# A change to a kernel

A Trainium2 kernel in Tile. Each change is traced through the code before it is run; then its result is given, and at the end why.

## The inputs

From the reference program:

~~~python
kernel_name = 'mk_decoder_preln_d1_seqx_r4_2af991'
~~~

The reference program's inputs, by name, type and shape:

~~~text
x: float32 [4, 512, 512]
ctx_2048: float32 [4, 64, 512]
L0_attn_Wq: float32 [2048, 512]
L0_attn_Wk: float32 [2048, 512]
L0_attn_Wv: float32 [2048, 512]
L0_attn_Wa: float32 [16, 512]
L0_attn_Wb: float32 [16, 512]
L0_attn_Wg: float32 [2048, 512]
L0_attn_Wo: float32 [512, 2048]
L0_attn_cw_q: float32 [2048, 4]
L0_attn_cb_q: float32 [2048]
L0_attn_cw_k: float32 [2048, 4]
L0_attn_cb_k: float32 [2048]
L0_attn_cw_v: float32 [2048, 4]
L0_attn_cb_v: float32 [2048]
L0_attn_A_log: float32 [16]
L0_attn_dt_bias: float32 [16]
L0_attn_norm_w: float32 [2048]
L0_xattn_Wq: float32 [512, 512]
L0_xattn_bq: float32 [512]
L0_xattn_Wkv: float32 [512, 1024]
L0_xattn_bkv: float32 [1024]
L0_xattn_Wp: float32 [512, 512]
L0_xattn_bp: float32 [512]
L0_ffn_ln1_w: float32 [512]
L0_ffn_ln2_w: float32 [512]
L0_ffn_wq: float32 [512, 2048]
L0_ffn_wk: float32 [512, 512]
L0_ffn_wv: float32 [512, 512]
L0_ffn_wo: float32 [2048, 512]
L0_ffn_qnorm_w: float32 [2048]
L0_ffn_knorm_w: float32 [512]
L0_ffn_router_w: float32 [512, 8]
L0_ffn_router_bias: float32 [8]
L0_ffn_wg: float32 [8, 512, 256]
L0_ffn_wu: float32 [8, 512, 256]
L0_ffn_wd: float32 [8, 256, 512]
~~~

## The kernel

This version passes the check below. Parts that the changes do not touch are left out, as marked.

~~~python
import itertools
from contextlib import ExitStack
import numpy as np
import concourse.bass as bass
import concourse.tile as tile
from concourse import mybir
from concourse._compat import with_exitstack
F32 = mybir.dt.float32
BF16 = mybir.dt.bfloat16
AF = mybir.ActivationFunctionType
ALU = mybir.AluOpType
AX = mybir.AxisListType
PSUM = bass.MemoryType.PSUM
DRAM = bass.MemoryType.DRAM
P = 128
B, S, D = 4, 512, 512
NT = B * S // P
TB = S // P
KD = D // P
H1 = 16
HG = 2
NHG = H1 // HG
VD = H1 * P
M = 256
# ... lines 25 to 28 left out
NE, NI = 8, 256
MASKED = -3.0e38
C_UP, C_LO, C_ONE, C_ID4, C_INV, N_TAB_A = 0, 1, 2, 3, 7, 15
C_ID, C_CAUSAL, C_ROPE, C_RANK, C_BEFORE, C_ONES, C_LIST, N_TAB = 0, 1, 2, 6, 7, 8, 9, 12
def _tables():
# ... lines 34 to 36 left out
    ta[:, C_UP] = r <= c
    ta[:, C_LO] = r > c
    ta[:, C_ONE] = 1.0
# ... lines 40 to 43 left out
    ang = (np.arange(S, dtype=np.float32)[:, None] * inv[None, :]).astype(np.float32)
# ... lines 45 to 48 left out
    t[:, C_RANK, NE : 2 * NE] = np.arange(NE) * B * S
    t[:, C_RANK, 16 : 16 + NT] = c[:, :NT] * P + r
    t[:, C_RANK, 32:96] = np.arange(64)
    t[:, C_BEFORE] = r < c
    t[:, C_ONES] = 1.0
    n = NE * (B * S + P) // P
    rows = np.zeros((P, n, 2), np.float32)
    rows[:, :, 0] = B * S + (np.arange(P * n) % P).reshape(P, n)
    t[:, C_LIST:].reshape(P, -1)[:, : 2 * n] = rows.reshape(P, 2 * n)
# ... lines 58 to 61 left out
def decoder(ctx: ExitStack, tc: tile.TileContext, a: dict, out: bass.AP):
    nc = tc.nc
    x_t = a["x"].rearrange("(i p) d -> p i d", p=P)
    out_t = out.rearrange("(i p) d -> p i d", p=P)
    const = ctx.enter_context(tc.tile_pool(name="const", bufs=1))
    tab = const.tile([P, C_LIST, P], F32, name="tab")
    nc.scalar.dma_start(tab[:, C_ID, :], a["tables"][:, C_ID, :])
    ident = tab[:, C_ID, :]
# ... lines 70 to 78 left out
    def rsqrt(dst, src, pool, add=0.0, mul=1.0):
# ... lines 80 to 92 left out
        yield
        for i in range(n):
            nc.vector.tensor_scalar(dst[:, i, :], src[:, i, :], mv[:, i, 0:1], rs[:, i : i + 1], ALU.subtract, ALU.mult)
# ... lines 96 to 102 stand in the diff
        for n, stream in enumerate(streams):
            stream = list(stream)
            todo.append([stream[0][0], n, 0, stream])
        while todo:
            t = min(todo, key=lambda t: t[:2])
            _, length, g, kind = t[3][0]
            try:
                next(g)
                t[0] += length / steps[kind]
                t[2] += 1
            except StopIteration:
                steps[kind] = max(t[2], 1)
                t[2] = 0
                del t[3][0]
                if t[3]:
                    t[0] = max(t[0], t[3][0][0])
                else:
                    todo.remove(t)
    def idle(n):
        for _ in range(n):
            yield
    def run(*gs):
        for g in gs:
            for _ in g:
                pass
# ... lines 128 to 130 left out
    def turns(*gs):
        gs = [(g, n) for g, n in gs if g is not None]
        while gs:
            left = []
            for g, n in gs:
                if all(next(g, gs) is not gs for _ in range(n)):
                    left.append((g, n))
            gs = left
            yield
    dram = ctx.enter_context(tc.tile_pool(name="dram", bufs=1, space=DRAM))
    def rows(pool, n, src, w):
        t = pool.tile([P, w], F32, name=n, bufs=1)
        nc.sync.dma_start(t, row(a[src], [P, w]))
        return t
    def transposed(src, pool, name, bufs=2):
        kind, eye = (F32, ident) if src.dtype == F32 else (BF16, ident_i)
        tp = p_b.tile([P, KD, P], kind, name="pb")
        for kd in range(KD):
            nc.tensor.transpose(tp[:, kd, :], src[:, kd * P : (kd + 1) * P], eye)
        t = pool.tile([P, KD, P], kind, name=name, bufs=bufs)
        nc.scalar.copy(t, tp)
        return t
    def levels(dst, src, s, n, width, pool, by=1.0):
# ... lines 154 to 159 left out
            nc.vector.tensor_scalar(r[:, :n], r[:, :n], by, None, ALU.mult)
        nc.vector.tensor_tensor(v, v, along(r[:, :n], width), ALU.mult)
        nc.vector.tensor_scalar(src, src, MAGIC, MAGIC, ALU.add, ALU.subtract)
# ... lines 163 to 174 stand in the diff
        xn = wx.tile([P, D], F32, name="xn", bufs=1)
        yield from layernorm(xn.unsqueeze(1), xi.unsqueeze(1), wx)
        yield
        xT = transposed(xn, wx, "xT")
        yield
        pq = p_b.tile([P, D], F32, name="pb")
        for kd in range(KD):
            nc.tensor.matmul(pq, xT[:, kd, :], wq[:, kd, :], start=kd == 0, stop=kd == KD - 1)
        q = wx.tile([P, D], F32, name="xn", bufs=1)
        nc.vector.tensor_tensor(q, pq, bq, ALU.add)
        yield
        qi = wx.tile([P, D], BF16, name="x_qi", bufs=1)
        step = wx.tile([P, H2], F32, name="x_step")
# ... lines 188 to 197 stand in the diff
                for j in range(3):
# ... lines 199 to 206 stand in the diff
            nc.vector.tensor_scalar(nm, nm, LN255, None, ALU.add)
            for r in range(2):
                for g in range(2):
                    h = 4 * (g0 + g) + r0 + r
                    nc.scalar.activation(
# ... lines 212 to 218 stand in the diff
        def turned(e, out):
            tp = p_b.tile([P, 2, 2, 2, P], BF16, name="pb")
            for r in range(2):
# ... lines 222 to 233 stand in the diff
            nc.vector.tensor_copy(wide.rearrange("p g (r d) -> p (g r) d", r=4), along(part, HD2))
            ts = p_b.tile([P, 2, P], F32, name="pb")
            for g in range(2):
# ... lines 237 to 239 left out
            for g in range(2):
                for kt in range(2):
                    for r in range(4):
                        h = 4 * (g0 + g) + r
                        nc.tensor.matmul(pa[r * HD2 : (r + 1) * HD2, g, :], x_val[:, kt, h * HD2 : (h + 1) * HD2], eTs[r // 2][:, r % 2, g, kt, :], start=kt == 0, stop=kt == 1)
            nc.vector.tensor_tensor(aT[:, g0 : g0 + 2, :], pa, by, ALU.mult)
# ... lines 246 to 253 stand in the diff
            if u > 0:
                yield from turned(es.pop(0), eTs)
            if u in (2, 4):
                yield from weighted(u - 2, eTs)
                eTs.clear()
# ... lines 259 to 269 stand in the diff
        live = st.enter_context(tc.tile_pool(name="a_live", bufs=6))
        w2 = st.enter_context(tc.tile_pool(name="a_2", bufs=2))
        small = st.enter_context(tc.tile_pool(name="a_small", bufs=4))
        second = st.enter_context(ExitStack())
        s2 = second.enter_context(tc.tile_pool(name="a_s2", bufs=1))
        first = st.enter_context(ExitStack())
        s1 = first.enter_context(tc.tile_pool(name="a_s1", bufs=2))
        p_b = st.enter_context(tc.tile_pool(name="a_pb", bufs=4, space=PSUM))
        p_s = st.enter_context(tc.tile_pool(name="a_ps", bufs=2, space=PSUM))
# ... lines 279 to 285 stand in the diff
        cw = pp[:, 0:192].rearrange("p (m h j) -> p m h j", m=3, h=H1)
        cb = pp[:, 192:240].rearrange("p (m h) -> p m h", m=3)
        nw = pp[:, 240:256]
# ... lines 289 to 294 left out
        CH = 129 * P
        BLK = 32 * P + 32
        SLOTS = 3
        at_d = [dram.tile([HG * TB, CH], F32, name=f"at_d{n}") for n in range(SLOTS)]
        inv_d = [[dram.tile([HG * TB, CH], F32, name=f"{k}_d{n}") for k in "tx"] for n in range(2)]
# ... lines 300 to 306 stand in the diff
                    nc.sync.dma_start(d.rearrange("c (p x) -> p c x", p=P), over(zero, HG * TB))
        elim = [s2.tile([2 * HG * TB * 4] + s, F32, name=n) for n, s in (("iA", [32, 32]), ("iT", [32, 32]), ("iW", [256]))]
# ... lines 309 to 322 left out
            return tc.issue_after(next(i for i in reversed(nc.cur_bb.bb.instructions) if i.engine == engine))
        seqs = {}
# ... lines 325 to 331 stand in the diff
                load(c)
            yield
# ... lines 334 to 339 left out
            for c in range(TB):
                t = x[c]
                run(norms_of[c])
# ... lines 343 to 347 left out
                if c == 0:
                    xnT = s2.tile([P, KD, S], F32, name="xnT", bufs=2)
# ... lines 350 to 354 left out
                if b > 0 and c + 2 < TB:
                    load(c + 2)
                    norms_of.append(layernorm(x[c + 2].unsqueeze(1), x[c + 2].unsqueeze(1), small))
# ... lines 358 to 386 left out
            for n, m in enumerate((C_UP, C_LO, C_ONE)):
                nc.tensor.matmul(pg[:, n, :], tab_a[:, m, :], lgf, start=True, stop=True)
# ... lines 389 to 411 left out
            gr = w2.tile([P, TB * 64], F32, name="Y6").rearrange("p (n t) -> p n t", n=2)[0 : H1 * TB]
            nc.scalar.copy(gr, tp)
            nc.gpsimd.memset(gr[:, 0, 0:1], 0.0)
            for n in range(2):
# ... lines 416 to 422 stand in the diff
                if m < B * NHG:
                    t = (s1 if n < 2 else s2).tile([P, KD, HG * P], F32, name=f"w{n}", bufs=1)
                    by.dma_start(t, a["a_w"][m % NHG][:, n])
                    weights[m, n] = t
        def conv(b, hg, p, m, wt, dst):
            h = hg * HG + p
            xnT = seqs[b][0]
            pj = p_b.tile([P, S], F32, name="pb")
# ... lines 431 to 438 left out
            ac = w2.tile([P, S], F32, name="cv", bufs=5)
            nc.scalar.activation(ac, pj, AF.Identity, bias=cb[:, m, h : h + 1], scale=cw[:, m, h, 3:4])
            yield
            for j in range(1, 4):
                nc.vector.scalar_tensor_tensor(ac[:, j:], pj[:, : S - j], cw[:, m, h, 3 - j : 4 - j], ac[:, j:], ALU.mult, ALU.add)
# ... lines 444 to 448 left out
        def stage1(m):
            b, hg = divmod(m, NHG)
            hh = slice(hg * HG, (hg + 1) * HG)
            wk, wq = weights.pop((m, 1)), weights.pop((m, 0))
            def rows(n):
                t = s1.tile([P, HG, S], F32, name=f"row{n}", bufs=1)
                nc.sync.dma_start(chunks(t), g_d[b, n, hg * HG * TB : (hg + 1) * HG * TB].rearrange("c t -> (c t)").partition_broadcast(P))
                return [t[:, p, :] for p in range(HG)]
            kT, kt = [], []
            ss = small.tile([P, HG * TB], F32, name="ss", bufs=2)
            for p in range(HG):
                t = live.tile([P, S], F32, name="kT")
                yield from conv(b, hg, p, 1, wk, t)
                kT.append(t)
                yield
            xnT, beta, gam, ngam, gend, gall = seqs[b]
            gb = rows(0)
            load_weights(m + 1, 1)
            for p in range(HG):
# ... lines 468 to 472 left out
                kt.append(t)
                for c in range(TB):
                    nc.scalar.activation(tp[:, c, :], tp[:, c, :], AF.Square, accum_out=ss[:, p * TB + c : p * TB + c + 1])
# ... lines 476 to 492 left out
            for p in range(HG):
# ... lines 494 to 498 left out
                at = live.tile([P, TB, P], F32, name="at", bufs=4)
                ats.append(at)
# ... lines 501 to 504 left out
            mb = rows(1)
            qh, qg, pt, sq, kd_ = [], [], [], [], []
            def product(p):
                pq = p_b.tile([P, TB, P], F32, name="pb")
                for c in range(TB):
                    cs = slice(c * P, (c + 1) * P)
                    nc.tensor.matmul(pq[:, c, :], kT[p][:, cs], qh[p][:, cs], start=True, stop=True)
                t = live.tile([P, TB, P], F32, name="pt", bufs=6)
                nc.vector.tensor_tensor(t, pq, em[p], ALU.mult)
                pt.append(t)
            def decayed(p):
                t = live.tile([P, TB, P], F32, name="kdec", bufs=4)
                scale(t, kt[p], ke, p)
                kd_.append(t)
            for p in range(HG):
                q = s1.tile([P, S], F32, name="qh")
                c = conv(b, hg, p, 0, wq, q)
# ... lines 522 to 525 left out
                qh.append(q)
                g = live.tile([P, S], F32, name="qg", bufs=6)
                nc.gpsimd.tensor_tensor(g, q, mb[p], ALU.mult)
                qg.append(g)
                t = w2.tile([P, S], F32, name="cv", bufs=5)
                nc.scalar.activation(t, q, AF.Square)
                sq.append(t)
# ... lines 533 to 537 left out
            for p in range(HG):
                for c in range(TB):
                    nc.tensor.matmul(pss[c * 32 : (c + 1) * 32, p, :], tab_a[:, C_ONE, 0:32], sq[p][:, c * P : (c + 1) * P], start=True, stop=True)
# ... lines 541 to 552 left out
        def load_blocks(m, ats):
            nb = HG * TB * 4
            A, T, W = (t[m % 2 * nb : (m % 2 + 1) * nb] for t in elim)
            nc.sync.dma_start(T.rearrange("p t j -> p (t j)"), a["a_tables"][0 : HG * TB * 4, C_INV : C_INV + 8, :].rearrange("p a b -> p (a b)"))
            nc.sync.dma_start(A, blocks(at_d[m % SLOTS]))
            inverses[m] = (A, T, W, ats)
# ... lines 559 to 565 stand in the diff
                eng.tensor_tensor(u, A[:, i, i + 1 :].unsqueeze(2).to_broadcast([nb, n, w]), T[:, i, :w].unsqueeze(1).to_broadcast([nb, n, w]), ALU.mult)
                eng.tensor_tensor(T[:, i + 1 :, :w], T[:, i + 1 :, :w], u, ALU.add)
                yield i
            dT, dX = inv_d[m % 2]
            with behind(mybir.EngineType.SP):
                nc.sync.dma_start(blocks(dT), T)
                eng.tensor_copy(A, T.rearrange("p t j -> p j t"))
                nc.sync.dma_start(blocks(dX), A)
            yield 31
            t = w2.tile([P, HG * TB, P], F32, name="T", bufs=1)
            x = w2.tile([P, HG * TB, P], F32, name="X", bufs=2)
# ... lines 577 to 582 left out
        def inversions(m, turn):
            n, loaded, left = 0, 0, True
            while left or turn:
                for _ in range(1 + n % 2):
# ... lines 587 to 593 left out
        def stage2_values(m):
            b, hg = divmod(m, NHG)
            nr, rq = keys[m][4:]
            wv, wg = weights.pop((m, 2)), weights.pop((m, 3))
            v_, gs = [], []
            for p in range(HG):
                t = yield from conv(b, hg, p, 2, wv, None)
# ... lines 601 to 604 left out
                v = w2.tile([P, TB, P], F32, name="vn", bufs=4)
                nc.vector.tensor_tensor(v, tp, along(nr[:, p * TB : (p + 1) * TB], P), ALU.mult)
                v_.append(v)
# ... lines 608 to 613 left out
            for p in range(HG):
                g = w2.tile([P, S], F32, name="gs", bufs=3)
                yield from conv(b, hg, p, 3, wg, g)
                gs.append(g)
# ... lines 618 to 622 left out
        def stage3(m):
            b, hg = divmod(m, NHG)
            xnT, beta, gam, ngam, gend, gall = seqs[b]
            kT, kd_, qg, pt, _, _ = keys.pop(m)
            Ts, Xs, ats = joined.pop(m)
# ... lines 628 to 656 left out
            for p in range(HG):
                y = w2.tile([P, TB, 64], F32, name="Y6")
                nc.scalar.copy(y[64:128], py[half[1 - p]])
                Y6.append(y)
# ... lines 661 to 668 left out
            t = w2.tile([P, HG, S], F32, name="rrow", bufs=1)
# ... lines 670 to 673 left out
            for c in range(TB):
                cs = slice(c * P, (c + 1) * P)
                rs = []
                for p in range(HG):
                    h = hg * HG + p
                    if c == 0:
                        rs.append(v_[p][:, 0, :])
# ... lines 681 to 685 left out
                    rs.append(r)
# ... lines 687 to 689 left out
                for p in range(HG):
# ... lines 691 to 694 left out
                    us.append(u)
# ... lines 696 to 712 left out
                st_ = nst
                if 0 < c <= HG:
                    nc.gpsimd.tensor_tensor(gs[c - 1], gs[c - 1], rb[c - 1], ALU.mult)
# ... lines 716 to 745 stand in the diff
            for c in range(TB):
                pw = p_b.tile([P, D], F32, name="pb")
# ... lines 748 to 754 stand in the diff
                yield
            if hg == NHG - 1:
# ... lines 757 to 763 stand in the diff
                yield
                for c in range(TB):
                    if c == 2:
                        yield from idle(2)
                    xr = xa[c]
                    nc.vector.scalar_tensor_tensor(xr, xr, rs[:, c : c + 1], xs[c], ALU.mult, ALU.add)
                    if c + 2 < TB:
                        load(c + 2)
# ... lines 772 to 788 stand in the diff
            yield
            t = w2.tile([P, HG, S], F32, name="rrow", bufs=1)
            ctxT = [t[:, kt, :].rearrange("p (c k) -> p c k", c=KD) for kt in range(2)]
            for kt in range(2):
                tp = p_b.tile([P, KD, P], F32, name="pb")
                for kd in range(KD):
                    nc.tensor.transpose(tp[:, kd, :], ctx_[kt][:, kd * P : (kd + 1) * P], ident)
                nc.scalar.copy(ctxT[kt], tp)
                yield
            for kt in range(2):
# ... lines 799 to 801 left out
                k = temp()
                nc.vector.tensor_tensor(k, pk, bk, ALU.add)
                yield
                step = small.tile([P, H2], F32, name="fq_s", bufs=1)
                levels(k, k, step, H2, HD2, small)
                kv_ = k.rearrange("p (n w) -> p n w", n=H2)
                nc.gpsimd.tensor_tensor(kv_, kv_, along(step, HD2), ALU.mult)
                yield
# ... lines 810 to 816 stand in the diff
                yield
                nc.vector.tensor_copy(pieces[:, 1, :], t)
                nc.vector.tensor_tensor(low, t, pieces[:, 1, :], ALU.subtract)
                yield
                for j, piece in enumerate((pieces[:, 0, :], pieces[:, 1, :], low)):
                    nc.sync.dma_start(x_kT_d[:, j, :, kt * P : (kt + 1) * P], piece.rearrange("p (c k) -> p c k", c=KD))
            for c in range(KD):
                pv = p_b.tile([P, 2, P], F32, name="pb")
                for kt in range(2):
                    for kd in range(KD):
                        nc.tensor.matmul(pv[:, kt, :], wv[kd // 2][:, kd % 2, c * P : (c + 1) * P], ctxT[kt][:, kd, :], start=kd == 0, stop=kd == KD - 1)
                both_ = temp()
                v, vi = both_[:, 0:M], both_[:, M:].bitcast(BF16)[:, 0:M]
                nc.vector.tensor_scalar(v, chunks(pv), bv[:, c : c + 1], None, ALU.add)
                yield
                levels(vi, v, x_sv[:, c : c + 1], 1, M, small)
# ... lines 833 to 836 left out
                t = temp().bitcast(BF16)[:, 0:M]
                nc.scalar.copy(t, chunks(tp))
                yield
                nc.sync.dma_start(x_val_d[:, :, c * P : (c + 1) * P], t.rearrange("p (k c) -> p k c", k=2))
        st.enter_context(tc.manual_schedule(engines={mybir.EngineType.Pool, mybir.EngineType.DVE, mybir.EngineType.Activation}))
        NP = B * NHG
        load_weights(0, 1, 0, 2, 3, by=nc.scalar)
# ... lines 844 to 846 left out
        nc.sync.dma_start(tab[:, C_ID + 1 :, :], a["tables"][:, C_ID + 1 : C_LIST, :])
        nc.scalar.activation(alog, alog, AF.Exp)
        run(itertools.islice(start, TB + 1))
        pair0 = stage1(0)
        run(turns((start, 1), (itertools.islice(pair0, 2 * HG * 2), 1)))
        run(itertools.islice(pair0, 3 * HG + 1))
        run(turns((stage2_inverse(0), 2), (chain(pair0, turns((stage1(1), 2), (stage2_values(0), 1))), 1), (prepare(), 1)))
        begun[1] = stage2_inverse(1)
        for m in range(NP):
            rest, turn = [], [0]
# ... lines 857 to 875 stand in the diff
                if (m + 2) % NHG == 0:
                    assert (m + 2) // NHG in seqs
                rest.append((stage1(m + 2), 2))
            if m + 1 < NP:
                rest.append((stage2_values(m + 1), 1))
                rest.append((inversions(m, turn), 2))
            if (m + 4) % NHG == 0 and (m + 4) // NHG < B:
                coming = prologue((m + 4) // NHG)
                rest.append((within(coming, turn), 1))
            elif (m + 3) % NHG == 0 and (m + 3) // NHG < B:
                rest.append((coming, 1))
            rest = turns(*rest)
            for _ in stage3(m):
# ... lines 889 to 895 stand in the diff
    nc.sync.dma_start(lists.rearrange("(p n) c -> p (n c)", p=P), a["tables"][:, C_LIST:N_TAB, :].rearrange("p a b -> p (a b)")[:, 0 : LISTS // P * 2])
    hd = dram.tile([CAP + P, D], F32, name="hd")
    acc = dram.tile([CAP + P, D], F32, name="acc")
    with ExitStack() as st:
        keep = st.enter_context(tc.tile_pool(name="b_keep", bufs=1, reuse_waits="tile"))
        small = st.enter_context(tc.tile_pool(name="b_small", bufs=4, reuse_waits="tile"))
        p_b = st.enter_context(tc.tile_pool(name="b_pb", bufs=6, space=PSUM, reuse_waits="tile"))
        p_1 = st.enter_context(tc.tile_pool(name="b_p1", bufs=1, space=PSUM, reuse_waits="tile"))
        wa = st.enter_context(tc.tile_pool(name="b_a", bufs=2, reuse_waits="tile"))
        mid = st.enter_context(ExitStack())
        wq_ = mid.enter_context(tc.tile_pool(name="b_q", bufs=2, reuse_waits="tile"))
        ln1 = rows(wq_, "ln1", "c_ln1", D)
        qw, kw = rows(wq_, "qw", "c_qn", H3 * P), rows(wq_, "kw", "c_kn", KV3 * P)
        ln2, rb = rows(keep, "ln2", "d_ln2", D), rows(keep, "rb", "d_rb", NE)
# ... lines 910 to 912 left out
        def rms(src, n, junk):
            ss = small.tile([P, 1], F32, name="rms_s")
            nc.scalar.activation(junk, src, AF.Square, accum_out=ss)
# ... lines 916 to 918 left out
        def rope(t, n, c):
            u = t.rearrange("p (h d) -> p h d", h=n)
            ang = tab[:, C_ROPE + c, :]
# ... lines 922 to 928 left out
        def norms(i):
            x2 = x2s.pop(i)
            x3 = wq_.tile([P, D], F32, name="x3", bufs=1)
            yield from layernorm(x3.unsqueeze(1), x2.unsqueeze(1), small)
# ... lines 933 to 935 left out
            nc.scalar.activation(h, x3, AF.Square, accum_out=ss)
# ... lines 937 to 942 left out
            hTs[i] = transposed(h, wq_, "hT", bufs=2)
# ... lines 944 to 946 left out
        kT = wa.tile([P, KV3, RING, P], F32, name="kT", bufs=1)
# ... lines 948 to 950 left out
        def load_q():
            n = pieces[0] % NQ
            w, c0 = chunk_q[n // 2]
            if pieces[0] < NQ * NT:
                t = wq_.tile([P, KD // 2, D], F32, name="c_q", bufs=4)
                nc.sync.dma_start(t, w[n % 2 * (D // 2) : (n % 2 + 1) * (D // 2), c0 : c0 + D].rearrange("(k p) c -> p k c", p=P))
                ahead_q.append(t)
            pieces[0] += 1
# ... lines 959 to 965 stand in the diff
        pieces = [0, 0]
        for _ in range(4):
            load_q()
        for _ in range(3):
            load_o()
# ... lines 971 to 977 stand in the diff
            def project():
                pj = p_b.tile([P, D], F32, name="pb")
                for kd in range(KD):
                    if kd % 2 == 0:
                        w = ahead_q.pop(0)
# ... lines 983 to 991 left out
            val = wa.tile([P, KV3, P], F32, name="val", bufs=RING)
# ... lines 993 to 1003 left out
            sq = small.tile([P, 4], F32, name="sq")
            before = None
            qT = []
            for g in range(4):
                pq = project()
                q = wq_.tile([P, D], F32, name="q")
                nc.scalar.activation(q, pq, AF.Square, accum_out=sq[:, g : g + 1])
                nc.vector.tensor_tensor(q, pq, qw[:, g * D : (g + 1) * D], ALU.mult)
                rope(q, 4, c)
                yield
                if before is not None:
                    qT.append(wa.tile([P, 4, P], F32, name="qT", bufs=6))
                    channels(before, qT[-1])
# ... lines 1017 to 1019 left out
            nc.vector.tensor_reduce(rq, sq, AX.X, ALU.add)
            rsqrt(rq, rq, small, add=1e-6 / SC2, mul=1.0 / (H3 * P) / SC2)
            yield
            qT.append(wa.tile([P, 4, P], F32, name="qT", bufs=6))
            channels(before, qT[-1])
            qs[i] = (qT, rq)
        early = {}
        def scores(i, g, out):
            c = i % TB
            at = (i - c) % RING
            runs = [(0, at, min(c + 1, RING - at))]
            if at + c + 1 > RING:
                runs.append((RING - at, 0, at + c + 1 - RING))
# ... lines 1033 to 1039 stand in the diff
                ps = p_b.tile([P, both, S // both], F32, name="pb")
                for m in range(both):
                    for k, j, w in runs:
                        nc.tensor.matmul(ps[:, m, k * P : (k + w) * P], qT[g][:, n + m, :], kT[:, g, j : j + w, :], start=True, stop=True)
                diag = ps[:, :, nk - P : nk]
                nc.vector.tensor_tensor(diag, diag, over(tab[:, C_CAUSAL, :], both), ALU.add)
                nc.vector.tensor_reduce(nm[:, n : n + both], ps[:, :, :nk], AX.X, ALU.max, negate=True)
                nc.vector.tensor_scalar(nm[:, n : n + both], nm[:, n : n + both], rq, None, ALU.mult)
                for m in range(both):
                    nc.scalar.activation(e[n + m][:, :nk], ps[:, m, :nk], AF.Exp, bias=nm[:, n + m : n + m + 1], scale=rq, accum_out=es[:, n + m : n + m + 1])
# ... lines 1050 to 1053 left out
            out.append(e)
            yield
        def attention(i):
# ... lines 1057 to 1059 left out
            def values(g, e):
                po = p_1.tile([P, 4, P], F32, name="po")
                for k, val in enumerate(vals):
# ... lines 1063 to 1065 left out
                    eT = wa.tile([P, 4, P], F32, name="eT", bufs=3)
                    nc.scalar.copy(eT, tp)
                    yield
                    nc.tensor.matmul(po, val[:, g, :], eT, start=k == 0, stop=k == c)
                oTs.append(wa.tile([P, 4, P], F32, name="oT"))
                nc.vector.tensor_copy(oTs[-1], po)
                yield
            def project(g):
                oT = oTs.pop(0)
                for h in range(0, 4, 2):
                    w = ahead_o.pop(0)
                    for m in range(2):
                        nc.tensor.matmul(pw, oT[:, h + m, :], w[:, m, :], start=g == 0 and h + m == 0, stop=g == 3 and h + m == 3)
                    load_o()
                    yield
            es = early.pop(i, [])
            if not es:
                yield from scores(i, 0, es)
            for g in range(4):
                if g < 3:
                    yield from scores(i, g + 1, es)
                elif i + 1 < NT:
# ... lines 1088 to 1091 left out
                if g == 1:
                    pw = p_1.tile([P, D], F32, name="pw")
                if g > 0:
                    yield from project(g - 1)
                if g == 3:
                    x3 = wa.tile([P, D], F32, name="x3_in")
                    nc.sync.dma_start(x3, x3d[i])
                yield from values(g, es.pop(0))
# ... lines 1100 to 1102 left out
            nc.vector.tensor_tensor(x3, pw, x3, ALU.add)
            xs[i] = x3
        xs, entered = {}, []
        lgt = keep.tile([P, NT, NE], F32, name="lgt")
        count = keep.tile([P, NE], F32, name="count")
        nc.vector.memset(count, 0.0)
        token = tab[:, C_RANK, 16 : 16 + NT]
# ... lines 1110 to 1116 stand in the diff
            nc.scalar.activation(h, x1, AF.Square, accum_out=ss)
            yield
            r = small.tile([P, 1], F32, name="rms_r")
# ... lines 1120 to 1123 left out
            nc.gpsimd.tensor_tensor(x2, x2, x1, ALU.add)
            nc.sync.dma_start(acc[i * P : (i + 1) * P], x2)
            yield
            hT = transposed(h, wa, "eT", bufs=3)
# ... lines 1128 to 1133 left out
        def route(i0, n):
# ... lines 1135 to 1152 left out
            for t in range(n):
                nc.tensor.matmul(pl[:, t, :], tab[:, C_BEFORE, :], key[:, t, :], start=True, stop=t == 0)
                for u in range(t):
                    nc.tensor.matmul(pl[:, t, :], tab[:, C_ONES, :], key[:, u, :], start=False, stop=u == t - 1)
            for t in range(n):
                nc.tensor.matmul(pl[:, n, :], tab[:, C_ONES, :], key[:, t, :], start=t == 0, stop=t == n - 1)
# ... lines 1159 to 1192 left out
        def table(n, tag, sizes, skipped, full, res):
# ... lines 1194 to 1217 left out
            at = small.tile([P, 1], mybir.dt.int32, name="at", bufs=1)
            nc.vector.tensor_copy(at, mine)
            both_ = small.tile([P, 2 * P], F32, name="both", bufs=1)
# ... lines 1221 to 1238 left out
            for k in range(2):
                nc.tensor.transpose(pe[:, k, :], both_[0:n].rearrange("p (s c) -> p c s", c=2)[:, k, :], ident[0:n, 0:n])
# ... lines 1241 to 1246 left out
        def crossing(i):
            g = cross(i)
            return chain(turns((norms(i - 1), 1), (itertools.islice(g, 6), 1)), g)
        def load_experts():
            while done[0] < 2:
                yield
            top.close()
            mid.close()
            we = st.enter_context(tc.tile_pool(name="d_w", bufs=1, reuse_waits="tile"))
            gu, d = we.tile([P, NE, KD, 2, NI], F32, name="w_gu"), we.tile([P, NE, NI // P, D], F32, name="w_d")
            experts_w.extend((gu, d))
            for e in range(NE):
                nc.sync.dma_start(gu[:, e, :, 0, :], a["d_wg"][e].rearrange("(k p) c -> p k c", p=P))
                yield
                nc.sync.dma_start(gu[:, e, :, 1, :], a["d_wu"][e].rearrange("(k p) c -> p k c", p=P))
                yield
                nc.sync.dma_start(d[:, e, :, :], a["d_wd"][e].rearrange("(k p) c -> p k c", p=P))
                yield
# ... lines 1265 to 1268 left out
        Q, X, W = 1.36, 3.1, 1.03
        at_x = [(2 - X + (i - 2) * W, W, crossing(i), "cross") for i in range(2, NT)]
        for n, t in enumerate((-0.6, 0.2, 1.0)):
            at_x[n] = (t, 0.8, *at_x[n][2:])
        at_x[-1] = (*at_x[-1][:2], last(chain(at_x[-1][2], norms(NT - 1))), "cross")
        at_q = [(i - Q, 1.0, qkv(i), "qkv") for i in range(NT)]
        for n, (t, d) in enumerate(((-0.6, 0.6), (0.0, 0.6), (0.6, 0.95))):
            at_q[n] = (t, d, *at_q[n][2:])
        at_q[-1] = (*at_q[-1][:2], last(at_q[-1][2]), "qkv")
        at_a = [(i, 1.0, attention(i), f"attention{i % TB}") for i in range(NT)]
        at_r, ahead, later = [], [], []
        for i in range(NT - 1):
            g, kind = rest_of(i), "rest_of"
            if i in (3, 7, 11):
                g, kind = chain(g, route(i - 3, 4)), "route"
            elif i == NT - 4:
                g, kind = chain(g, table(EARLY, "e", count, None, True, ahead)), "route"
            elif i == NT - 2:
# ... lines 1287 to 1293 stand in the diff
        def col(k, b):
            t, n = (ahead, b + EARLY) if b < 0 else (later, b)
            return t[k][:, n : n + 1]
        def where(b):
            return bass.IndirectOffsetOnAxis(col(0, b).bitcast(mybir.dt.uint32), 0)
        def reach(b):
            return 3 * S if b < 0 else CAP + P
        def fetch_rows(b):
            t = wa.tile([P, 4, P], F32, name="qT", bufs=6)
# ... lines 1303 to 1305 left out
        def expert_of(b):
            if b == -EARLY or b >= 0 and b % 11 == 0:
                who, n, m = (ahead[2], 0, EARLY) if b < 0 else (later[2], b, 11)
                _, vs = nc.values_load_multi_w_load_instructions(
# ... lines 1310 to 1318 left out
        hTs, acts = {}, {}
        def turned(b):
            t = rows_of.pop(b)
# ... lines 1322 to 1324 left out
            hTs[b] = wa.tile([P, KD, P], F32, name="eT", bufs=3)
            nc.vector.tensor_copy(hTs[b], tp)
        def gate_up(b):
            hT = hTs.pop(b)
            e = expert_of(b)
# ... lines 1330 to 1336 stand in the diff
        def down(b):
            sg = acts.pop(b)
# ... lines 1339 to 1345 stand in the diff
            for k in range(NI // P):
                nc.tensor.matmul(py, aT[:, k * P : (k + 1) * P], w_d[:, bass.ds(experts[b], 1), k, :], start=k == 0, stop=k == NI // P - 1)
            y = wa.tile([P, 4, P], F32, name="val", bufs=RING).rearrange("p a b -> p (a b)")
            nc.scalar.activation(y, py, AF.Identity, scale=col(1, b))
            n = reach(b)
            nc.gpsimd.indirect_dma_start(acc[0:n, :], where(b), y, None, bounds_check=n - 1, compute_op=ALU.add)
            yield
        def blocks_of(b0, b1, fetched):
# ... lines 1354 to 1361 left out
            for b in range(b0, b1):
# ... lines 1363 to 1370 left out
                run(d)
# ... lines 1372 to 1375 left out
        run(turns((end_of, 1), (itertools.islice(first, EARLY * 3 - 3), 1)))
        for b in range(4):
            fetch_rows(b)
        run(first, blocks_of(0, NBLK - EARLY, 4))
        nc.sync.dma_start(out, acc[0:CAP])
_OUT = (B, S, D)
def _layouts(i):
# ... lines 1383 to 1385 left out
    d = {"tables": t, "a_tables": ta, "x": A(i["x"]).reshape(B * S, D)}
# ... lines 1387 to 1391 left out
    cw = np.stack([A(i[f"L0_attn_cw_{c}"]) for c in "qkv"]).reshape(3, H1, P, 4)
    cb = np.stack([A(i[f"L0_attn_cb_{c}"]) for c in "qkv"]).reshape(3, H1, P)
# ... lines 1394 to 1399 left out
    d["ctx"] = A(i["ctx_2048"]).reshape(M, D)
    bkv = A(i["L0_xattn_bkv"])
    d.update(b_wq=i["L0_xattn_Wq"], b_wkv=i["L0_xattn_Wkv"], b_wp=i["L0_xattn_Wp"], b_bq=i["L0_xattn_bq"], b_bp=i["L0_xattn_bp"])
    d.update(b_bk=bkv[:D], b_bv=bkv[D:].reshape(KD, P).T)
    f = {n: i[f"L0_ffn_{n}"] for n in ("wq", "wk", "wv", "wo", "qnorm_w", "knorm_w", "ln1_w", "ln2_w", "router_w", "router_bias", "wg", "wu", "wd")}
    d.update(c_wq=f["wq"], c_wk=f["wk"], c_wv=f["wv"], c_wo=f["wo"], c_qn=f["qnorm_w"], c_kn=f["knorm_w"], c_ln1=f["ln1_w"])
# ... lines 1406 to 1424 left out
~~~

## The check

Each version is built for the chip and then run in the instruction-level simulator with its race detector on. The run must end, and the outputs must be finite and agree with the reference within bounds. A version can fail by a data race, a semaphore race, a deadlock, NaN or inf, wrong values, a read of memory that it has not written, or a refusal by the build. The simulator fills memory that was never written with NaN and refuses most reads of bytes that still belong to an earlier tile. Tile gives a tile its slot at its first write; tiles of one tag take their slots in the order in which the code first writes them, while other ready work may be reordered; a deadlock over slots is found when the kernel is built.

## Change 1, to the kernel above

~~~diff
--- before.py
+++ after.py
@@ -96,7 +96,7 @@
     def chain(*gs):
         for g in gs:
             yield from g
-    steps = {"cross": 30, "qkv": 12, "rest_of": 4, "route": 10, "load": 26}
+    steps = {"output": 14, "cross": 30, "qkv": 12, "rest_of": 4, "route": 10, "load": 26}
     steps.update((f"attention{c}", n) for c, n in enumerate((37, 41, 53, 57)))
     def weave(*streams):
         todo = []
@@ -163,12 +163,13 @@
         nc.vector.tensor_scalar(dst, src, 127.0, -127.0, ALU.min, ALU.max)
     x1d, x2d, x3d = (dram.tile([NT, P, D], F32, name=n) for n in ("x1d", "x2d", "x3d"))
     x_kT_d, x_val_d = dram.tile([P, 3, KD, M], BF16, name="x_kT_d"), dram.tile([P, 2, D], BF16, name="x_val_d")
+    ao = ctx.enter_context(tc.tile_pool(name="a_o", bufs=2))
     top = ctx.enter_context(ExitStack())
-    hTs, x2s, xis = {}, {}, {}
-    def cross(i):
+    hTs, x2s, xis, fronts = {}, {}, {}, {}
+    def front(i):
         xi = xis.pop(i, None)
         if xi is None:
-            xi = wx.tile([P, D], F32, name="xi", bufs=2)
+            xi = wx.tile([P, D], F32, name="xi", bufs=1)
             nc.sync.dma_start(xi, x1d[i])
             yield
             yield
@@ -188,10 +189,12 @@
         levels(qi, q, step, H2, HD2, wx, float(1.0 / np.sqrt(np.float32(HD2))))
         yield
         yield
-        qT = transposed(qi, wx, "x_qT", bufs=1)
+        fronts[i] = transposed(qi, wx, "x_qT"), step
         yield
+    def back(i):
+        qT, step = fronts.pop(i)
         aT = wx.tile([P, KD, P], F32, name="xT")
-        ssum = wx.tile([P, KD, 4], F32, name="ssum")
+        ssum = wz.tile([P, KD, 4], F32, name="ssum")
         def scores(g0, r0, out):
             ps = [p_b.tile([P, 2, M], F32, name="pb") for _ in range(2)]
             for g in range(2):
@@ -199,8 +202,8 @@
                     for r in range(2):
                         rs = slice((r0 + r) * HD2, (r0 + r + 1) * HD2)
                         nc.tensor.matmul(ps[r][:, g, :], qT[rs, g0 + g, :], x_kT[rs, j, g0 + g, :], start=j == 0, stop=j == 2)
-            nm = wx.tile([P, 2, 2], F32, name="nm")
-            e = wx.tile([P, 4, M], F32, name="x_e")
+            nm = wz.tile([P, 2, 2], F32, name="nm")
+            e = wz.tile([P, 4, M], F32, name="x_e")
             for r in range(2):
                 nc.vector.tensor_reduce(nm[:, r, :], ps[r], AX.X, ALU.max, negate=True)
             nc.vector.tensor_tensor(nm, nm, step.rearrange("p (g r) -> p r g", r=4)[:, r0 : r0 + 2, g0 : g0 + 2], ALU.mult)
@@ -212,7 +215,7 @@
                         e[:, 2 * r + g, :], ps[r][:, g, :], AF.Exp, bias=nm[:, r, g : g + 1], scale=step[:, h : h + 1], accum_out=ssum[:, g0 + g, r0 + r : r0 + r + 1]
                     )
             yield
-            ei = wx.tile([P, 2, 2, M], BF16, name="x_ei")
+            ei = wz.tile([P, 2, 2, M], BF16, name="x_ei")
             nc.vector.tensor_scalar(ei.rearrange("p r g m -> p (r g m)"), e.rearrange("p n m -> p (n m)"), MAGIC, MAGIC, ALU.add, ALU.subtract)
             out.append(ei)
             yield
@@ -222,12 +225,12 @@
                 for g in range(2):
                     for kt in range(2):
                         nc.tensor.transpose(tp[:, r, g, kt, :], e[:, r, g, kt * P : (kt + 1) * P], ident_i)
-            eT = wx.tile([P, 2, 2, 2, P], BF16, name="x_eT")
+            eT = wz.tile([P, 2, 2, 2, P], BF16, name="x_eT")
             nc.scalar.copy(eT, tp)
             out.append(eT)
             yield
         def weighted(g0, eTs):
-            both_ = wx.tile([P, 2, 2, P], F32, name="xn", bufs=1)
+            both_ = wz.tile([P, 2, 2, P], F32, name="x_by", bufs=1)
             wide, by = both_[:, 0], both_[:, 1]
             part = ssum[:, g0 : g0 + 2, :].rearrange("p g r -> p (g r)")
             nc.vector.reciprocal(part, part)
@@ -246,8 +249,11 @@
             yield
         es, eTs = [], []
         for u in range(5):
+            if u == 3:
+                x2 = wz.tile([P, D], F32, name="x2", bufs=2)
+                nc.sync.dma_start(x2, x1d[i])
             if u == 3 and 1 < i < NT - 1:
-                xis[i + 1] = wx.tile([P, D], F32, name="xi", bufs=2)
+                xis[i + 1] = wx.tile([P, D], F32, name="xi", bufs=1)
                 nc.sync.dma_start(xis[i + 1], x1d[i + 1])
             if u < 4:
                 yield from scores(u // 2 * 2, u % 2 * 2, es)
@@ -259,11 +265,12 @@
         pw = p_b.tile([P, D], F32, name="pb")
         for kd in range(KD):
             nc.tensor.matmul(pw, aT[:, kd, :], wpj[:, kd, :], start=kd == 0, stop=kd == KD - 1)
-        x2 = wx.tile([P, D], F32, name="x2", bufs=2)
-        nc.vector.tensor_tensor(x2, pw, bp, ALU.add)
-        nc.gpsimd.tensor_tensor(x2, x2, xi, ALU.add)
-        (nc.gpsimd if i < 2 else nc.sync).dma_start(x2d[i], x2)
+        nc.vector.tensor_tensor(x2, pw, x2, ALU.add)
+        nc.gpsimd.tensor_tensor(x2, x2, bp, ALU.add)
+        nc.gpsimd.dma_start(x2d[i], x2)
         x2s[i] = x2
+    def cross(i):
+        return chain(front(i), back(i))
     with ExitStack() as st:
         keep = st.enter_context(tc.tile_pool(name="a_keep", bufs=1))
         seq = st.enter_context(tc.tile_pool(name="a_seq", bufs=2))
@@ -279,7 +286,6 @@
         p_o = st.enter_context(tc.tile_pool(name="a_po", bufs=1, space=PSUM))
         tab_a = keep.tile([P, C_INV, P], F32, name="tab_a")
         nc.scalar.dma_start(tab_a, a["a_tables"][:, 0:C_INV, :])
-        up, ones1 = tab_a[:, C_UP, :], tab_a[:, C_ONE, 0:1]
         id4 = tab_a[:, C_ID4 : C_ID4 + 4, :].rearrange("p a b -> p (a b)")
         pp = keep.tile([P, 256], F32, name="pp")
         nc.scalar.dma_start(pp, a["a_chan"])
@@ -300,7 +306,7 @@
         g_d = dram.tile([B, 2, H1 * TB, P], F32, name="g_d")
         r_d = [dram.tile([HG * TB, P], F32, name=f"r_d{n}") for n in range(SLOTS)]
         def clear():
-            zero = w2.tile([P, S], F32, name="og", bufs=2)[:, 0 : CH // P]
+            zero = ao.tile([P, S], F32, name="og", bufs=2)[:, 0 : CH // P]
             nc.gpsimd.memset(zero, 0.0)
             for t in inv_d:
                 for d in t:
@@ -325,7 +331,7 @@
         def prologue(b):
             x = []
             def load(c):
-                t = w2.tile([P, D], F32, name="xa", bufs=4) if b == 0 and c > 1 else w2.tile([P, D], F32, name="x_in", bufs=2)
+                t = ao.tile([P, D], F32, name="xa", bufs=4) if b == 0 and c > 1 else ao.tile([P, D], F32, name="x_in", bufs=2)
                 nc.sync.dma_start(t, x_t[:, b * TB + c, :])
                 x.append(t)
             for c in range(TB if b == 0 else 2):
@@ -416,7 +422,7 @@
                 nc.sync.dma_start(g_d[b, n], gr[:, n, :])
             seqs[b] += [beta, gam, ngam, gend, gall]
             yield
-        acc = {}
+        sums = {}
         weights = {}
         def load_weights(m, *what, by=nc.sync):
             for n in what:
@@ -559,7 +565,7 @@
         def stage2_inverse(m):
             nb = HG * TB * 4
             A, T, W, ats = inverses.pop(m)
-            eng = nc.vector if m % 2 == 0 else nc.gpsimd
+            eng = nc.vector if m % 2 == 0 or m == NP - 1 else nc.gpsimd
             for i in range(31):
                 n, w = 31 - i, i + 1
                 u = W[:, : n * w].rearrange("p (a b) -> p a b", a=n)
@@ -716,30 +722,30 @@
                 yield
             og = []
             if hg == 0:
-                acc[b] = w2.tile([P, S], F32, name="acc", bufs=1)
+                sums[b] = ao.tile([P, S], F32, name="acc", bufs=1)
             for p in range(HG):
-                o_ = w2.tile([P, S], F32, name="og", bufs=2)
+                o_ = ao.tile([P, S], F32, name="og", bufs=2)
                 nc.vector.scalar_tensor_tensor(o_, chunks(po[p]), nw[:, hg * HG + p : hg * HG + p + 1], gs[p], ALU.mult, ALU.mult)
                 og.append(o_)
             for p in range(HG):
                 sq = w2.tile([P, S], F32, name="cv", bufs=5)
                 nc.vector.tensor_tensor(sq, chunks(po[p]), rb[p], ALU.mult)
                 if hg == 0 and p == 0:
-                    nc.scalar.activation(acc[b], sq, AF.Square)
+                    nc.scalar.activation(sums[b], sq, AF.Square)
                 else:
                     nc.scalar.activation(sq, sq, AF.Square)
-                    nc.gpsimd.tensor_tensor(acc[b], acc[b], sq, ALU.add)
+                    nc.gpsimd.tensor_tensor(sums[b], sums[b], sq, ALU.add)
             outs[m] = og
         xa = {}
         def output(m):
             b, hg = divmod(m, NHG)
             og = outs.pop(m)
-            wot = w2.tile([P, HG, D], F32, name="wot", bufs=2)
+            wot = ao.tile([P, HG, D], F32, name="wot", bufs=2)
             nc.sync.dma_start(wot, a["a_wo"][hg])
             xs = []
             def load(c):
-                xs.append(w2.tile([P, D], F32, name="x_in", bufs=2))
-                nc.sync.dma_start(xs[c], x_t[:, b * TB + c, :])
+                xs.append(ao.tile([P, D], F32, name="x_in", bufs=2))
+                (nc.gpsimd if m == NP - 1 else nc.sync).dma_start(xs[c], x_t[:, b * TB + c, :])
             if hg == NHG - 1:
                 load(0)
                 load(1)
@@ -748,7 +754,7 @@
                 for p in range(HG):
                     nc.tensor.matmul(pw, og[p][:, c * P : (c + 1) * P], wot[:, p, :], start=p == 0, stop=p == HG - 1)
                 if hg == 0:
-                    xa[c] = w2.tile([P, D], F32, name="xa", bufs=4)
+                    xa[c] = ao.tile([P, D], F32, name="xa", bufs=4)
                     nc.vector.tensor_copy(xa[c], pw)
                 else:
                     nc.vector.tensor_tensor(xa[c], pw, xa[c], ALU.add)
@@ -757,7 +763,7 @@
                 yield from idle(2)
                 pq = p_b.tile([P, TB], F32, name="pb")
                 for c in range(TB):
-                    nc.tensor.matmul(pq[:, c : c + 1], acc[b][:, c * P : (c + 1) * P], ones1, start=True, stop=True)
+                    nc.tensor.matmul(pq[:, c : c + 1], sums[b][:, c * P : (c + 1) * P], tab[:, C_ONES, 0:1], start=True, stop=True)
                 rs = small.tile([P, TB], F32, name="a_rs")
                 yield
                 rsqrt(rs, pq, small, add=1e-6, mul=1.0 / VD)
@@ -772,17 +778,17 @@
                     (nc.gpsimd if m == NP - 1 else nc.sync).dma_start(x1d[b * TB + c], xr)
                     yield
         def prepare():
-            ctx_ = [w2.tile([P, D], F32, name="og", bufs=2) for _ in range(2)]
+            ctx_ = [ao.tile([P, D], F32, name="og", bufs=2) for _ in range(2)]
             for kt in range(2):
                 nc.sync.dma_start(ctx_[kt], a["ctx"][kt * P : (kt + 1) * P])
             wk = [live.tile([P, S], F32, name="qg", bufs=6) for _ in range(2)]
             wk += [chunks(live.tile([P, TB, P], F32, name="pt", bufs=6)) for _ in range(2)]
             for kd in range(KD):
                 nc.sync.dma_start(wk[kd], a["b_wkv"][kd * P : (kd + 1) * P, 0:D])
-            wv = [w2.tile([P, HG, D], F32, name="wot", bufs=2) for _ in range(2)]
+            wv = [ao.tile([P, HG, D], F32, name="wot", bufs=2) for _ in range(2)]
             for kd in range(KD):
                 nc.sync.dma_start(wv[kd // 2][:, kd % 2, :], a["b_wkv"][kd * P : (kd + 1) * P, D : 2 * D])
-            temp = lambda: w2.tile([P, D], F32, name="xa", bufs=4)
+            temp = lambda: ao.tile([P, D], F32, name="xa", bufs=4)
             bk, bv = temp(), small.tile([P, KD], F32, name="x_bv", bufs=1)
             nc.sync.dma_start(bk, row(a["b_bk"], [P, D]))
             nc.sync.dma_start(bv, a["b_bv"])
@@ -810,7 +816,7 @@
                 tp = p_b.tile([P, KD, P], F32, name="pb")
                 for kd in range(KD):
                     nc.tensor.transpose(tp[:, kd, :], k[:, kd * P : (kd + 1) * P], ident)
-                t, low = temp(), w2.tile([P, D], F32, name="og", bufs=2).bitcast(BF16)[:, 0:D]
+                t, low = temp(), ao.tile([P, D], F32, name="og", bufs=2).bitcast(BF16)[:, 0:D]
                 pieces = k.bitcast(BF16).rearrange("p (j c) -> p j c", j=2)
                 nc.scalar.copy(pieces[:, 0, :], chunks(tp))
                 nc.vector.tensor_tensor(t, chunks(tp), pieces[:, 0, :], ALU.subtract)
@@ -857,19 +863,25 @@
             if m == NP - 2:
                 first.close()
                 x_keep = top.enter_context(tc.tile_pool(name="x_keep", bufs=1, side="right", reuse_waits="tile"))
-                wq, wpj = (x_keep.tile([P, KD, D], F32, name=n) for n in ("wq", "wpj"))
+                wq = x_keep.tile([P, KD, D], F32, name="wq")
                 nc.sync.dma_start(wq, a["b_wq"].rearrange("(k p) c -> p k c", p=P))
-                nc.sync.dma_start(wpj, a["b_wp"].rearrange("(k p) c -> p k c", p=P))
-                bq, bp = rows(x_keep, "bq", "b_bq", D), rows(x_keep, "bp", "b_bp", D)
-                x_kT, x_val = x_keep.tile([P, 3, KD, M], BF16, name="x_kT"), x_keep.tile([P, 2, D], BF16, name="x_val")
+                bq = rows(x_keep, "bq", "b_bq", D)
+                x_kT = x_keep.tile([P, 3, KD, M], BF16, name="x_kT")
                 nc.sync.dma_start(x_kT, x_kT_d)
-                nc.sync.dma_start(x_val, x_val_d)
+                wx = top.enter_context(tc.tile_pool(name="b_x", bufs=2, side="right", reuse_waits="tile"))
+                rest.append((chain(idle(4), front(0), front(1)), 1))
             if m == NP - 1:
                 second.close()
+                v_keep = top.enter_context(tc.tile_pool(name="v_keep", bufs=1, side="right", reuse_waits="tile"))
+                wpj = v_keep.tile([P, KD, D], F32, name="wpj")
+                nc.sync.dma_start(wpj, a["b_wp"].rearrange("(k p) c -> p k c", p=P))
+                bp = rows(v_keep, "bp", "b_bp", D)
+                x_val = v_keep.tile([P, 2, D], BF16, name="x_val")
+                nc.sync.dma_start(x_val, x_val_d)
                 for kd in range(KD):
                     nc.gpsimd.tensor_scalar(wpj[:, kd, :], wpj[:, kd, :], x_sv[:, kd : kd + 1], None, ALU.mult)
-                wx = top.enter_context(tc.tile_pool(name="b_x", bufs=2, side="right", reuse_waits="tile"))
-                rest.append((cross(0), 2))
+                wz = top.enter_context(tc.tile_pool(name="b_v", bufs=2, side="right", reuse_waits="tile"))
+                rest.append((chain(back(0), back(1)), 2))
             if m:
                 rest.append((chain(idle(1), output(m - 1)), 1))
             if m + 2 < NP:
@@ -889,7 +901,6 @@
                 next(rest, None)
             turn.clear()
             run(rest)
-        run(turns((output(NP - 1), 1), (cross(1), 2)))
     CAP = B * S
     LISTS = NE * CAP + NE * P
     lists = dram.tile([LISTS, 2], F32, name="lists")
@@ -959,7 +970,7 @@
         def load_o():
             n = pieces[1] % NO
             if pieces[1] < NO * NT:
-                t = wa.tile([P, 2, D], F32, name="c_o", bufs=3)
+                t = wa.tile([P, 2, D], F32, name="c_o", bufs=1) if pieces[1] % 3 == 2 else ao.tile([P, 2, D], F32, name="wot", bufs=2)
                 nc.sync.dma_start(t, a["c_wo"][n * 2 * P : (n + 1) * 2 * P].rearrange("(k p) c -> p k c", p=P))
                 ahead_o.append(t)
             pieces[1] += 1
@@ -971,7 +982,7 @@
         zero = wa.tile([P, 4, P], F32, name="eT", bufs=3).rearrange("p a b -> p (a b)")
         nc.gpsimd.memset(zero, 0.0)
         for t in (hd, acc):
-            nc.sync.dma_start(t[CAP : CAP + P], zero)
+            nc.gpsimd.dma_start(t[CAP : CAP + P], zero)
         def qkv(i):
             c = i % TB
             hT = hTs.pop(i)
@@ -1033,7 +1044,7 @@
             nk = (c + 1) * P
             qT, rq = qs[i]
             both = 2 if c < 2 else 1
-            e = [wa.tile([P, S], F32, name="e", bufs=8) for _ in range(4)]
+            e = [ao.tile([P, S], F32, name="xa", bufs=4) for _ in range(4)] if g % 2 == 0 else [ao.tile([P, S], F32, name=n, bufs=2) for n in ("og", "og", "x_in", "x_in")]
             es = small.tile([P, 4], F32, name="es")
             nm = small.tile([P, 4], F32, name="nm")
             for n in range(0, 4, both):
@@ -1110,7 +1121,7 @@
         rank_row, first_row = tab[:, C_RANK, 0:NE], tab[:, C_RANK, NE : 2 * NE]
         def rest_of(i):
             x1 = xs.pop(i)
-            x2 = wa.tile([P, D], F32, name="x2_in", bufs=1)
+            x2 = ao.tile([P, D], F32, name="acc", bufs=1)
             nc.sync.dma_start(x2, x2d[i])
             ss = small.tile([P, 1], F32, name="rms_s")
             h = wa.tile([P, D], F32, name="h2", bufs=1)
@@ -1287,7 +1298,7 @@
                 g, kind = chain(g, route(12, 3)), "route"
             at_r.append((i + 1.06, 0.5, g, kind))
         run(norms(0))
-        weave(at_a, at_q, at_x, at_r, [(NT - Q, 0.9, load_experts(), "load")])
+        weave(at_a, at_q, at_x, at_r, [(-0.6, 0.4, output(NP - 1), "output")], [(NT - Q, 0.9, load_experts(), "load")])
         w_gu, w_d = experts_w
         end_of = chain(rest_of(NT - 1), route(NT - 1, 1), table(NBLK - EARLY, "", count, done_early, False, later))
         rows_of, experts = {}, {}
@@ -1330,7 +1341,7 @@
             pg = p_b.tile([P, 2, NI], F32, name="pb")
             for kd in range(KD):
                 nc.tensor.matmul(pg, hT[:, kd, :], w_gu[:, bass.ds(e, 1), kd, :, :], start=kd == 0, stop=kd == KD - 1)
-            sg = wa.tile([P, S], F32, name="e", bufs=8)[:, 0:NI]
+            sg = ao.tile([P, S], F32, name="xa", bufs=4)[:, 0:NI]
             nc.scalar.activation(sg, pg[:, 0, :], AF.Silu)
             nc.vector.tensor_tensor(sg, sg, pg[:, 1, :], ALU.mult)
             acts[b] = sg
@@ -1339,7 +1350,7 @@
             tp = p_b.tile([P, NI // P, P], F32, name="pb")
             for k in range(NI // P):
                 nc.tensor.transpose(tp[:, k, :], sg[:, k * P : (k + 1) * P], ident)
-            aT = wa.tile([P, S], F32, name="e", bufs=8)
+            aT = ao.tile([P, S], F32, name=("og", "x_in")[b % 2], bufs=2)
             nc.scalar.copy(aT[:, 0:NI], tp.rearrange("p a b -> p (a b)"))
             yield
             py = p_1.tile([P, D], F32, name=("po", "pw")[b % 2])
~~~

### Trace

1. The hunks, in order.
- `steps` gains `"output": 14`.
- New pool `ao` (`a_o`), entered before `top` and never closed by it. `cross` is split into `front(i)` and `back(i)`, and `xi` drops to one slot.
- `x_qT` goes to two slots. `ssum`, `nm`, `x_e`, `x_ei`, `x_eT`, `x_by` and `x2` go to `wz`. `x2` is now preloaded from `x1d[i]`.
- `up, ones1` are removed. `og`, `xa`, `x_in`, `acc`, `wot` move from `w2` to `ao`. The dict `acc` becomes `sums`. The last inversion runs on the Vector engine.
- `output` uses `tab[:, C_ONES, 0:1]`. For the last pair, the x loads go by gpsimd.
- `x_keep` is split. `wx` opens at m = NP-2, `v_keep` and `wz` at NP-1. The fronts and backs of tiles 0 and 1 join `rest`.
- The final `run(turns((output(NP - 1), 1), ...))` is removed, and `output(NP - 1)` becomes a stream of `weave`.
- `load_o` takes `wot` (two slots) for two loads in three and `c_o` (one slot) for the third. The two zero-row stores move to gpsimd.
- `e`, `x2_in`, `sg` and `aT` of the second part move to the `ao` tags `xa`, `og`, `x_in`, `acc`.

2. Split of `cross`. Does `back(i)` find what it needs? `fronts[i] = transposed(qi, wx, "x_qT"), step` is written at the end of `front`, and `chain(front(i), back(i))` starts the body of `back` only after `front` ends. Before the weave, `front(0)` and `front(1)` both finish in the trip m = 30 because of `run(rest)`; `back(0)` runs at m = 31. That holds two `x_qT` and two `x_step`, and both tags have two slots. This closes.

3. `xi` with one slot. In `front` the printed use is `layernorm(xn.unsqueeze(1), xi.unsqueeze(1), wx)`. The residual is now read from `x2`, so `xis[i + 1]` at u == 3 of `back(i)` reuses a slot whose reader is already behind it. For i = 2 the new tile is `xi(3)`, and for i = 14 it is `xi(15)`. This closes.

4. `x2` with two slots, now first written at u == 3. At i = 2 the slot wanted is that of `x2(0)`, read by `norms(0)`, which `run(norms(0))` emits before the weave. At i = 3 it is that of `x2(1)`, read by `norms(1)` inside `crossing(2)`. The sum is still projection + x1 + `bp`. The Pool instruction `nc.gpsimd.tensor_tensor(x2, x2, bp, ALU.add)` has only SBUF operands, and PSUM tile `pw` is read by the Vector engine alone.

5. Names seen by the late `output(NP - 1)`. `acc` is later rebound to a DRAM tile, and the dict is now `sums`. `small` and `p_b` are rebound to `b_small` and `b_pb`, which are open pools when the generator runs. `tab_a` lives in the closed `keep`, but the matmul now reads `tab[:, C_ONES, 0:1]`. `t[:, C_ONES] = 1.0` fills it, and the load of `tab[:, C_ID + 1 :, :]` brings it in. Tiles `og`, `xa` and `sums[3]` are in `ao`, which is still open. These names resolve.

6. Is `x1d[12..15]` written before it is read? The stores come in the output stream at times -0.6 to -0.2. The first read, `xis[12]`, is made in `back(11)`, around time 7 to 8. Reads for tiles 2 and 3 concern batch 0, stored long before. This closes.

7. Space. Of the printed tags, the first right-hand stage holds `wq` 8192, `bq` 2048 and `x_kT` 6144. `wx` adds `xi` 2048, `xn` 2048, `xT` 4096, `x_qi` 1024, `x_qT` 2048 and small tiles. That makes 27648 bytes plus a few hundred, against 28672 earlier.
The whole right side grows by about 1 KiB: `x_qT` +1, `xi` -2, `x_by` +2. In the second part `ao` holds 26 KiB and `wa` gives back 16 (`e`) + 8 (`c_o`) + 2 (`x2_in`) = 26 KiB. The full total has left-out terms and cannot be formed, but the growth is small.

8. Tag `wot` across the two parts. The code runs, before `weave`:
`for _ in range(3): load_o()`.
With `pieces[1]` = 0, 1, 2 the choice `c_o if pieces[1] % 3 == 2 else ... "wot"` gives: piece 0 `wot`, piece 1 `wot`, piece 2 `c_o`. The earlier user, `output(30)`, was emitted in the trip m = 31 and its matmuls release its slot. So pieces 0 and 1 occupy both `wot` slots.
`output(NP - 1)` is a generator whose body has not started. Its first step is inside `weave`, and there it executes
`wot = ao.tile([P, HG, D], F32, name="wot", bufs=2)` and `nc.sync.dma_start(wot, a["a_wo"][hg])`.
This tile comes after pieces 0 and 1, and must wait for one of them to be released.

9. Who releases piece 0? `w = ahead_o.pop(0)` in `attention(0)`'s `project(0)`, which runs at g == 1. Piece 1 is popped next, in the same `project(0)`. `ahead_o` has no other printed reader. `at_a` starts `attention(0)` at time 0. The output stream starts at -0.6, and `todo` always takes the smallest time, so output's first step precedes every step of `attention(0)`. Could a reordering let `attention(0)` run ahead and free the slot?

10. That turns on what `attention(0)` needs. `project(0)` multiplies `oT`, which comes from `values(0, ...)`, which needs `e` from `scores(0, 0)`. `early.pop(0, [])` is empty, because `early` starts empty and the only advance scoring is under `elif i + 1 < NT` inside an attention. `scores` writes `ps = p_b.tile([P, both, S // both], F32, name="pb")`.
Output's first matmul writes `pw = p_b.tile([P, D], F32, name="pb")`, and `p_b` is the same `b_pb` pool by then. It reads output's `wot`. Output has 0.4 of time divided over 14 estimated steps, about 0.029 a step, so it reaches this matmul near -0.6, before time 0. Tiles of one tag are first written in code order, so `ps` of `attention(0)` cannot be given a slot before output's `pw` is written, although `pb` has six slots.

11. The circle: output's `wot` waits for piece 0 or 1 to be released; those wait for `project(0)` of `attention(0)`; that waits for `ps`; `ps` stands behind output's `pw` on tag `pb`; `pw` is written by the matmul that reads output's `wot`. No slot count on `pb` breaks it.
A second, independent edge agrees. `scores(0, 0)` takes four `xa` tiles, whose slots hold `xa[0..3]`. These are released only after output's `nc.vector.scalar_tensor_tensor(xr, xr, ...)` and store, which follow the same matmuls. So even without the order on `pb`, attention's `e` waits for output to finish while output waits for attention.

12. Remaining places. In `scores`, odd g uses `og` ×2 and `x_in` ×2, even g uses `xa` ×4. At most two `e` sets live together, of opposite parity, so that steady state fits. `sg` and `aT` in the expert part rotate over `xa`, `og` and `x_in`, and the attention readers are already emitted. The zero stores on gpsimd are tracked writes. The `eng` change only moves pair 31 to the Vector engine, with the same operands in SBUF.

13. Weighing. Steps 2 to 6 and 12 close, and the space question in step 7 stays a small residual. The cycle in steps 8 to 11 rests on printed lines and exists on every schedule: both `wot` slots are held by weights that only `attention(0)` consumes, while `output(NP - 1)` still needs one and `attention(0)` needs output's `xa` slots. The forecast is a slot deadlock, found when the kernel is built.

Verdict before the run: it deadlocks (chance of passing: 5 in 100).

### Result

The version deadlocked.

~~~text
DeadlockException: Deadlock detected!
Tile x_in_17457 (needed by I-17458, InstDMACopy from kernel.py::748) is waiting for a slot of tag 'x_in' (without tag= or offset=, a tile's tag is its name) of pool 'a_o' (bufs=2); all of that tag's slots are held by x_in_17310, x_in_17312.
Tile xi_18328 (needed by I-18329, InstDMACopy from kernel.py::257) is waiting for a slot of tag 'xi' (without tag= or offset=, a tile's tag is its name) of pool 'b_x' (bufs=1); all of that tag's slots are held by xi_17666.
Tile wot_17308 (needed by I-17309, InstDMACopy from kernel.py::744) is waiting for a slot of tag 'wot' (without tag= or offset=, a tile's tag is its name) of pool 'a_o' (bufs=2); all of that tag's slots are held by wot_17239, wot_17241.
Tile acc_18524 (needed by I-18525, InstDMACopy from kernel.py::1125) is waiting for a slot of tag 'acc' (without tag= or offset=, a tile's tag is its name) of pool 'a_o' (bufs=1); all of that tag's slots are held by acc_13700.
Tile c_q_17336 (needed by I-17337, InstDMACopy from kernel.py::967) is waiting for a slot of tag 'c_q' (without tag= or offset=, a tile's tag is its name) of pool 'b_q' (bufs=4); all of that tag's slots are held by c_q_17235, c_q_17237, c_q_17283, c_q_17287.
Tile c_o_18117 (needed by I-18118, InstDMACopy from kernel.py::974) is waiting for a slot of tag 'c_o' (without tag= or offset=, a tile's tag is its name) of pool 'b_a' (bufs=1); all of that tag's slots are held by c_o_17243.
Tile x2_18934 (needed by I-18935, InstDMACopy from kernel.py::254) is waiting for a slot of tag 'x2' (without tag= or offset=, a tile's tag is its name) of pool 'b_v' (bufs=2); all of that tag's slots are held by x2_17664, x2_18326.
If the tiles on a line above must be live at the same time, raise bufs= for their tag or give some of them another tag.
  line 1433, in kernel: nc = _program(arrays)
  line 1427, in _program: with tile.TileContext(nc) as tc:
~~~

## Trying a fix

Steps 8 to 11 found this fault. wot_17239 and wot_17241 are the two `load_o` pieces; wot_17308 is the projection weight of `output(NP - 1)`, and its pending x_in_17457 and acc_18524 wait behind it. The repair must trace that output's four projections before any `load_o`.

~~~diff
--- before.py
+++ after.py
@@ -978,4 +978,6 @@
         for _ in range(4):
             load_q()
+        closing = output(NP - 1)
+        run(itertools.islice(closing, TB))
         for _ in range(3):
             load_o()
@@ -1299,5 +1301,5 @@
             at_r.append((i + 1.06, 0.5, g, kind))
         run(norms(0))
-        weave(at_a, at_q, at_x, at_r, [(-0.6, 0.4, output(NP - 1), "output")], [(NT - Q, 0.9, load_experts(), "load")])
+        weave(at_a, at_q, at_x, at_r, [(-0.6, 0.4, closing, "output")], [(NT - Q, 0.9, load_experts(), "load")])
         w_gu, w_d = experts_w
         end_of = chain(rest_of(NT - 1), route(NT - 1, 1), table(NBLK - EARLY, "", count, done_early, False, later))
~~~

The first TB yields of `output` cover all matmuls that read its `wot`, so pieces 0 and 1 then follow its last use. Those steps need the four `xa`, two `og`, two `x_in` and open `b_pb` slots, all available. The other ten or so steps stay in `weave` and end before `attention(0)` asks for `xa`. Left are the space total, the left-out lines and a fault elsewhere in the large change that the deadlock hid. Chance of passing: 80 in 100.

The patched version passed the check.

The run confirms that tracing output's projections ahead of the prefetches removes the slot cycle; it tested both edits together and was not on a chip. The patch cures the fault for the check. It gives up the weaving of output's first four steps. The cause's "must trace that output's four projections" is too strong: the code needs output's `wot` written before piece 1, so one step would likely do. "its pending x_in_17457 and acc_18524" is half wrong: `acc_18524` is the `x2` of `rest_of`.

## Why change 1 failed

The deciding rule is the checker's: Tile gives a slot at a tile's first write, and tiles of one tag are first written in code order. Before the change `output(NP - 1)` was run to its end ahead of the second part, and `load_o` and `e` had tags of their own in `wa`, so neither could hold a slot that the other needed.

On a chip. The build stops while the instructions are being ordered, so no program exists and nothing reaches a chip.

The trace in hindsight. The forecast was right, by the real cause. Step 8 decided it by running `pieces[1]` = 0, 1, 2; steps 9 to 11 closed the circle, and the message confirms both `wot` holders. Step 6 is off in "around time 7 to 8": `back(11)` belongs to the item starting at 2 - 3.1 + 9 × 1.03 = 8.17 and ending at 9.20, which leaves its conclusion intact. The `pb` edge of step 10 rests on the same-tag order and is not named in the message; the `xa` edge of step 11, also unnamed there, suffices without it. The space doubt of step 7 is settled by the patched version's pass.

To carry over. When work is deferred into a woven stream and a pool tag is shared with a later phase, list the first writes of that tag in code order, prefetches emitted before the weave included. Check that no earlier holder can be released only by work that needs the deferred stream to finish.
